# A change to a kernel

A Trainium2 kernel in Tile for eight cores. Each change is traced through the code before it is run; then its result is given, and at the end why.

## The inputs

From the reference program:

~~~python
kernel_name = 'mk_flamingo_gated_d1_seqx_r4_231fa4'
~~~

The reference program's inputs, by name, type and shape, before any split over the cores:

~~~text
x: bfloat16 [8, 512, 256]
ctx_1024: bfloat16 [8, 512, 256]
g_xattn: bfloat16 [1]
g_ffn: bfloat16 [1]
L0_xattn_Wq: bfloat16 [256, 256]
L0_xattn_Wkv: bfloat16 [256, 512]
L0_xattn_Wout: bfloat16 [256, 256]
L0_xattn_bout: bfloat16 [256]
L0_ffn_w_red: bfloat16 [256, 16]
L0_ffn_wg: bfloat16 [8, 16]
L0_ffn_w1: bfloat16 [8, 256, 1024]
L0_ffn_b1: bfloat16 [8, 1024]
L0_ffn_w2: bfloat16 [8, 1024, 256]
L0_ffn_b2: bfloat16 [8, 256]
~~~

## The kernel

This version passes the check below.

~~~python
import concourse.bass as bass
import concourse.tile as tile
from concourse import mybir
from concourse.libnrt import PhysicalAddress
from concourse.replica_groups import get_dma_mask_from_physical, logical_to_physical_core_id
F32 = mybir.dt.float32
BF = mybir.dt.bfloat16
F16 = mybir.dt.float16
I32 = mybir.dt.int32
ALU = mybir.AluOpType
ACTF = mybir.ActivationFunctionType
AX = mybir.AxisListType
ENG = mybir.EngineType
GROUP = [list(range(8))]
SAFE = 75.0
class Meter:
    def __init__(self, engine, cost):
        self.engine, self.cost, self.t = engine, cost, 0.0
    def __getattr__(self, name):
        call = getattr(self.engine, name)
        if name in ("shape_register", "move_shape"):
            return call
        def metered(*a, **k):
            self.t += self.cost(a, k)
            return call(*a, **k)
        return metered
def free_size(ap):
    if not hasattr(ap, "shape"):
        return 64
    n = 1
    for d in ap.shape[1:]:
        n *= d
    return n
def dve_us(a, k):
    out = k.get("out", a[0] if a else None)
    return (100 + 0.7 * max(free_size(x) for x in [out, k.get("in_", out), k.get("in0", out)])) / 960
def pe_us(a, k):
    return max(0.025, free_size(k.get("rhs", a[0] if a else None)) / 1950 + 0.003)
def input_shard_spec():
    b = (("core_a", "core_b", "hbm"), None, None)
    return {"x": b, "ctx_1024": b}
def kernel(tc, ins, outs):
    nc = tc.nc
    V, S, G, T = Meter(nc.vector, dve_us), nc.scalar, nc.gpsimd, Meter(nc.tensor, pe_us)
    x_d = ins["x"].rearrange("o (j p) d -> p (o j) d", p=128)
    c_d = ins["ctx_1024"].rearrange("o (j p) d -> p (o j) d", p=128)
    from contextlib import ExitStack
    with ExitStack() as st:
        man = st.enter_context(ExitStack())
        man.enter_context(tc.manual_schedule(engines={ENG.PE, ENG.Activation, ENG.DVE, ENG.Pool}))
        cst = st.enter_context(tc.tile_pool(name="cst", bufs=1))
        wk = st.enter_context(tc.tile_pool(name="wk", bufs=1))
        psx = st.enter_context(ExitStack())
        ps = psx.enter_context(tc.tile_pool(name="ps", bufs=2, space=bass.MemoryType.PSUM))
        def big(name, dt=F32, shape=(128, 2, 512)):
            return ps.tile(list(shape), dt, name=name, tag="big", bufs=2)
        def one(name, dt=F32, shape=(128, 512)):
            return ps.tile(list(shape), dt, name=name, tag="one", bufs=3)
        x_sb = cst.tile([128, 4, 256], BF, name="x_sb")
        c_sb = cst.tile([128, 4, 256], BF, name="c_sb")
        wkv = cst.tile([128, 2, 512], BF, name="wkv")
        wq = cst.tile([128, 2, 256], BF, name="wq")
        wo = cst.tile([128, 2, 256], BF, name="wo")
        wred = cst.tile([128, 2, 16], BF, name="wred")
        wg = cst.tile([8, 16], BF, name="wg")
        b1 = cst.tile([128, 1024], BF, name="b1")
        b2 = cst.tile([128, 256], BF, name="b2")
        bo = cst.tile([128, 256], BF, name="bo")
        gx = cst.tile([128, 2], BF, name="gx")
        w1 = cst.tile([128, 8, 2, 1024], BF, name="w1")
        w2 = cst.tile([128, 8, 8, 256], BF, name="w2")
        nc.sync.dma_start(out=x_sb[:], in_=x_d)
        nc.scalar.dma_start(out=c_sb[:], in_=c_d)
        nc.sync.dma_start(out=wq[:], in_=ins["L0_xattn_Wq"][:, :].rearrange("(k p) f -> p k f", p=128))
        nc.scalar.dma_start(out=wkv[:], in_=ins["L0_xattn_Wkv"][:, :].rearrange("(k p) f -> p k f", p=128))
        zz = wk.tile([128, 512], BF, name="zz")
        V.memset(zz[:], 0.0)
        idb = cst.tile([128, 128], BF, name="idb")
        V.memset(idb[:], 1.0)
        G.affine_select(out=idb[:], in_=idb[:], pattern=[[-1, 128]], compare_op=ALU.is_equal, fill=0.0, base=0, channel_multiplier=1)
        mhalf = cst.tile([128, 4], F32, name="mhalf")
        V.memset(mhalf[:], -0.5)
        warm = wk.tile([128, 1], F32, name="warm")
        S.activation(warm[:], mhalf[:, 0:1], ACTF.Exp)
        hme = cst.tile([128, 8, 128], BF, name="hme")
        V.memset(hme[:], 1.0)
        G.affine_select(out=hme[:], in_=hme[:], pattern=[[-16, 8], [0, 128]], compare_op=ALU.is_ge, fill=0.0, base=0, channel_multiplier=1)
        G.affine_select(out=hme[:], in_=hme[:], pattern=[[16, 8], [0, 128]], compare_op=ALU.is_ge, fill=0.0, base=15, channel_multiplier=-1)
        vaug = cst.tile([128, 8, 16, 17], BF, name="vaug")
        V.memset(vaug[:, :, :, 16:17], 1.0)
        every = cst.tile([128, 4, 8, 256], BF, name="every")
        cc = st.enter_context(tc.collective(replica_groups=GROUP, shared_outs=[every[:]], sems=4))
        cT = cst.tile([128, 2, 512], BF, name="cT")
        xT = cst.tile([128, 2, 512], BF, name="xT")
        xn = cst.tile([128, 4, 256], BF, name="xn")
        kT = cst.tile([128, 2, 1024], BF, name="kT")
        qT = cst.tile([128, 2, 512], BF, name="qT")
        QE = {}
        mv4 = wk.tile([128, 4, 2], F32, name="mv4")
        st4 = wk.tile([128, 4, 6], F32, name="st4")
        rs4 = wk.tile([128, 4], F32, name="rs4")
        def ln1_stats(a, b):
            for j in range(a, b):
                V.bn_stats(out=st4[:, j], in_=x_sb[:, j])
            for j in range(a, b):
                V.bn_aggr(out=mv4[:, j], in_=st4[:, j])
            V.tensor_scalar(out=rs4[:, a:b], in0=mv4[:, a:b, 1], scalar1=1e-5, scalar2=None, op0=ALU.add)
            G.tensor_tensor(out=rs4[:, a:b], in0=rs4[:, a:b], in1=mhalf[:, a:b], op=ALU.pow)
        def ln1_norm(a, b):
            for j in range(a, b):
                V.tensor_scalar(out=xn[:, j], in0=x_sb[:, j], scalar1=mv4[:, j, 0:1], scalar2=rs4[:, j:j + 1], op0=ALU.subtract, op1=ALU.mult)
        def ln1_T(a, b):
            n = 128 * (b - a)
            p = one("ptx", BF, (128, 2, n))
            for j in range(a, b):
                for k in range(2):
                    T.transpose(p[:, k, 128 * (j - a):128 * (j - a) + 128], xn[:, j, 128 * k:128 * k + 128], idb[:])
            V.tensor_copy(xT[:, :, 128 * a:128 * b], p[:])
        def proj(dst, w, col, src, eng):
            n = src.shape[-1]
            p = one("pp")
            for k in range(2):
                T.matmul(p[:, 0:n], lhsT=w[:, k, col:col + 128], rhs=src[:, k], start=k == 0, stop=k == 1)
            if eng is S:
                S.copy(dst, p[:, 0:n])
            else:
                V.tensor_copy(dst, p[:, 0:n])
        def vproj(src, base, j0, m):
            p = one("pv")
            for jj in range(m):
                for k in range(2):
                    T.matmul(p[:, 256 * jj:256 * jj + 256], lhsT=src[:, k, 128 * (j0 + jj):128 * (j0 + jj) + 128], rhs=wkv[:, k, 256:512],
                             start=jj == 0 and k == 0, stop=k == 1, skip_group_check=True)
            V.tensor_copy(vaug[:, base:base + m, :, 0:16], p[:, 0:256 * m].rearrange("p (a h d) -> p a h d", a=m, h=16))
        def expand(t):
            QE[t] = cst.tile([128, 2, 8, 128], BF, name="QE", tag="QE", bufs=2)
            for hf in range(2):
                V.tensor_tensor(
                    out=QE[t][:, hf],
                    in0=qT[:, hf, 128 * t:128 * t + 128].unsqueeze(1).to_broadcast([128, 8, 128]),
                    in1=hme[:],
                    op=ALU.mult,
                )
                yield
        def busy(n):
            pf = big("pf")
            for i in range(n):
                T.matmul(pf[:, 0], lhsT=zz[:, 0:128], rhs=zz[:], start=True, stop=True)
        busy(6)
        pt = big("pt", BF, (128, 2, 512))
        for j in range(4):
            for k in range(2):
                T.transpose(pt[:, k, 128 * j:128 * j + 128], c_sb[:, j, 128 * k:128 * k + 128], idb[:])
        for k in range(2):
            S.copy(cT[:, k], pt[:, k])
        px = big("px", BF, (128, 4, 2, 128))
        xr = wk.tile([128, 4, 2, 128], BF, name="xr")
        for j in range(4):
            for k in range(2):
                T.transpose(px[:, j, k], x_sb[:, j, 128 * k:128 * k + 128], idb[:])
        S.copy(xr[:, 0:2], px[:, 0:2])
        ln1_stats(0, 1)
        ln1_norm(0, 1)
        ln1_T(0, 1)
        ln1_stats(1, 4)
        proj(kT[:, 0, 0:512], wkv, 0, cT, S)
        for hf in range(2):
            proj(qT[:, hf, 0:128], wq, 128 * hf, xT[:, :, 0:128], V)
        S.copy(xr[:, 2:4], px[:, 2:4])
        proj(kT[:, 1, 0:512], wkv, 128, cT, S)
        for _ in expand(0):
            pass
        ln1_norm(1, 4)
        def prologue_rest():
            vproj(cT, 0, 0, 2)
            ln1_T(1, 4)
            yield
            for hf in range(2):
                proj(kT[:, hf, 512:640], wkv, 128 * hf, xT[:, :, 0:128], V)
            vproj(xT, 4, 0, 1)
            yield
            vproj(cT, 2, 2, 2)
            yield
            for hf in range(2):
                proj(qT[:, hf, 128:512], wq, 128 * hf, xT[:, :, 128:512], V)
            yield
            yield from expand(1)
            for hf in range(2):
                proj(kT[:, hf, 640:1024], wkv, 128 * hf, xT[:, :, 128:512], V)
            yield
            vproj(xT, 5, 1, 1)
            vproj(xT, 6, 2, 2)
        G.memset(b1[:], 0.0)
        G.memset(b2[:], 0.0)
        nc.sync.dma_start(out=wred[:], in_=ins["L0_ffn_w_red"][:, :].rearrange("(k p) f -> p k f", p=128))
        nc.sync.dma_start(out=wg[:], in_=ins["L0_ffn_wg"][:, :])
        nc.sync.dma_start(out=gx[:, 0:1], in_=ins["g_xattn"][:].partition_broadcast(128))
        nc.sync.dma_start(out=gx[:, 1:2], in_=ins["g_ffn"][:].partition_broadcast(128))
        nc.sync.dma_start(out=bo[:], in_=ins["L0_xattn_bout"][:].partition_broadcast(128))
        nc.sync.dma_start(out=wo[:], in_=ins["L0_xattn_Wout"][:, :].rearrange("(k p) f -> p k f", p=128))
        nc.sync.dma_start(out=b1[0:8, :], in_=ins["L0_ffn_b1"][:, :])
        nc.sync.dma_start(out=b2[0:8, :], in_=ins["L0_ffn_b2"][:, :])
        for e in range(8):
            nc.sync.dma_start(out=w1[:, e], in_=ins["L0_ffn_w1"][e].rearrange("(k p) f -> p k f", p=128))
            nc.sync.dma_start(out=w2[:, e], in_=ins["L0_ffn_w2"][e].rearrange("(k p) f -> p k f", p=128))
        idf = cst.tile([128, 128], F32, name="idf")
        idh = cst.tile([128, 128], F16, name="idh")
        G.memset(idf[:], 1.0)
        G.affine_select(out=idf[:], in_=idf[:], pattern=[[-1, 128]], compare_op=ALU.is_equal, fill=0.0, base=0, channel_multiplier=1)
        V.tensor_copy(idh[:], idb[:])
        ones = cst.tile([128, 128], BF, name="ones")
        G.memset(ones[:], 1.0)
        ut = cst.tile([128, 128], BF, name="ut")
        G.affine_select(out=ut[:], in_=ones[:], pattern=[[1, 128]], compare_op=ALU.is_gt, fill=0.0, base=0, channel_multiplier=-1)
        iota = cst.tile([128, 384], F16, name="iota")
        G.iota(iota[:], pattern=[[1, 384]], base=0, channel_multiplier=0, allow_small_or_imprecise_dtypes=True)
        pid4 = cst.tile([128, 4], F32, name="pid4")
        G.iota(pid4[:], pattern=[[128, 4]], base=0, channel_multiplier=1, allow_small_or_imprecise_dtypes=True)
        io8 = cst.tile([128, 8], F32, name="io8")
        G.iota(io8[:], pattern=[[1, 8]], base=0, channel_multiplier=0, allow_small_or_imprecise_dtypes=True)
        ec = cst.tile([128, 8], F32, name="ec")
        G.memset(ec[:], 2.718281828459045)
        attn_slow = cst.tile([128, 4, 256], BF, name="attn_slow")
        G.memset(attn_slow[:], 0.0)
        flag_box = []
        def bound():
            sq = wk.tile([128, 4096], BF, name="sq", tag="hT", bufs=2)
            sqq = sq[:, 0:1024].rearrange("p (h t) -> p h t", h=2)
            sqk = sq[:, 1024:3072].rearrange("p (h t) -> p h t", h=2)
            for hf in range(2):
                V.tensor_tensor(out=sqk[:, hf], in0=kT[:, hf], in1=kT[:, hf], op=ALU.mult)
                V.tensor_tensor(out=sqq[:, hf], in0=qT[:, hf], in1=qT[:, hf], op=ALU.mult)
                yield
            yield
            pn = one("pn")
            n = 0
            for hf in range(2):
                for src, m in ((sqq, 4), (sqk, 8)):
                    for j in range(m):
                        c = (hf * 4 + j) * 8 if src is sqq else 64 + (hf * 8 + j) * 8
                        if n == 12:
                            yield
                        T.matmul(pn[:, c:c + 8], lhsT=src[:, hf, 128 * j:128 * j + 128], rhs=hme[:, :, 0], start=n == 0, stop=True, skip_group_check=True)
                        n += 1
            mx2 = wk.tile([128, 2], F32, name="mx2")
            V.reduce_max(out=mx2[:, 0:1], in_=pn[:, 0:64], axis=AX.X)
            V.reduce_max(out=mx2[:, 1:2], in_=pn[:, 64:192], axis=AX.X)
            yield
            pm = one("pm")
            for i in range(2):
                T.transpose(pm[0:1, 128 * i:128 * i + 128], mx2[:, i:i + 1], idf[:])
            mxa = wk.tile([1, 2], F32, name="mxa")
            V.reduce_max(out=mxa[:], in_=pm[0:1, 0:256].rearrange("p (a b) -> p a b", a=2), axis=AX.X)
            fl = wk.tile([1, 1], F32, name="fl")
            V.tensor_tensor(out=fl[:], in0=mxa[:, 0:1], in1=mxa[:, 1:2], op=ALU.mult)
            flb = wk.tile([128, 1], BF, name="flb")
            V.memset(flb[:], 0.0)
            V.tensor_scalar(out=flb[0:1, :], in0=fl[:], scalar1=(SAFE * 4.0) ** 2, scalar2=None, op0=ALU.is_gt)
            yield
            yield
            pf = one("pf")
            T.matmul(pf[:, 0:1], lhsT=ones[:], rhs=flb[:], start=True, stop=True)
            flag = wk.tile([128, 1], I32, name="flag")
            V.tensor_copy(flag[:], pf[:, 0:1])
            yield
            flag_box.append(flag)
        tg = wk.tile([128, 2], F32, name="tg")
        S.activation(tg[:], gx[:], ACTF.Tanh)
        x1 = cst.tile([128, 4, 256], F32, name="x1")
        gc = cst.tile([128, 2, 9], F32, name="gc")
        gcs = cst.tile([128, 2, 2, 9], BF, name="gcs")
        wgo = cst.tile([128, 2, 2, 9], BF, name="wgo")
        base9 = cst.tile([128, 4, 9], F32, name="base9")
        def gating_weights():
            for j in range(4):
                V.scalar_tensor_tensor(out=x1[:, j], in0=bo[:], scalar=tg[:, 0:1], in1=x_sb[:, j], op0=ALU.mult, op1=ALU.add)
            pc = one("pc")
            for k in range(2):
                T.matmul(pc[:, 0:16], lhsT=ones[:], rhs=wred[:, k, :], start=k == 0, stop=k == 1)
            yield
            csum = wk.tile([128, 16], F32, name="csum")
            V.tensor_scalar(out=csum[:], in0=pc[:, 0:16], scalar1=1.0 / 256, scalar2=None, op0=ALU.mult)
            wrc = wk.tile([128, 2, 16], F32, name="wrc")
            for k in range(2):
                V.tensor_tensor(out=wrc[:, k], in0=wred[:, k], in1=csum[:], op=ALU.subtract)
            wgf = wk.tile([8, 16], F32, name="wgf")
            wsq = wk.tile([8, 16], F32, name="wsq")
            wss = wk.tile([8, 1], F32, name="wss")
            half8 = wk.tile([8, 1], F32, name="half8")
            V.memset(half8[:], 0.5)
            V.tensor_copy(wgf[:], wg[:])
            V.tensor_tensor(out=wsq[:], in0=wgf[:], in1=wgf[:], op=ALU.mult)
            V.reduce_sum(out=wss[:], in_=wsq[:], axis=AX.X)
            G.tensor_tensor(out=wss[:], in0=wss[:], in1=half8[:], op=ALU.pow)
            yield
            yield
            V.tensor_scalar(out=wss[:], in0=wss[:], scalar1=1e-4, scalar2=None, op0=ALU.max)
            V.reciprocal(out=wss[:], in_=wss[:])
            V.tensor_scalar(out=wgf[:], in0=wgf[:], scalar1=wss[:], scalar2=None, op0=ALU.mult)
            yield
            pw = one("pw")
            T.transpose(pw[0:16, 0:8], wgf[:], idf[0:8, 0:8])
            for k in range(2):
                T.transpose(pw[0:16, 128 + 128 * k:256 + 128 * k], wrc[:, k], idf[:])
            yield
            wgT = wk.tile([16, 384], F32, name="wgT")
            V.tensor_copy(wgT[:, 0:8], pw[0:16, 0:8])
            V.tensor_copy(wgT[:, 128:384], pw[0:16, 128:384])
            yield
            pg = one("pg")
            V.memset(gc[:, :, 8:9], 1.0 / 256)
            for k in range(2):
                T.matmul(pg[:, 8 * k:8 * k + 8], lhsT=wgT[:, 128 + 128 * k:256 + 128 * k], rhs=wgT[:, 0:8], start=k == 0, stop=True, skip_group_check=True)
            yield
            V.tensor_copy(gc[:, :, 0:8], pg[:, 0:16].rearrange("p (k e) -> p k e", k=2))
            V.tensor_copy(gcs[:, 0], gc[:])
            V.tensor_tensor(out=gcs[:, 1], in0=gc[:], in1=gcs[:, 0], op=ALU.subtract)
            pwo = one("pwo", BF, (128, 3, 256))
            for k in range(2):
                T.transpose(pwo[:, 2, 128 * k:128 * k + 128], bo[:, 128 * k:128 * k + 128], idb[:])
            for ko in range(2):
                for ki in range(2):
                    T.transpose(pwo[:, ko, 128 * ki:128 * ki + 128], wo[:, ki, 128 * ko:128 * ko + 128], idb[:])
            woT = wk.tile([128, 2, 256], BF, name="woT")
            V.tensor_copy(woT[:], pwo[:, 0:2])
            boT = wk.tile([128, 2, 128], BF, name="boT")
            V.tensor_copy(boT[:], pwo[:, 2].rearrange("p (k t) -> p k t", k=2))
            yield
            yield
            pwg = one("pwg")
            n = 0
            for ki in range(2):
                for ko in range(2):
                    for w in range(2):
                        T.matmul(pwg[:, 16 * ki:16 * ki + 9], lhsT=woT[:, ko, 128 * ki:128 * ki + 128], rhs=gcs[:, w, ko], start=n == 0, stop=n % 4 == 3, skip_group_check=True)
                        n += 1
            wgo_f = wk.tile([128, 2, 9], F32, name="wgo_f")
            V.tensor_scalar(out=wgo_f[:], in0=pwg[:, 0:32].rearrange("p (k e) -> p k e", k=2)[:, :, 0:9], scalar1=tg[:, 0:1], scalar2=None, op0=ALU.mult)
            V.tensor_copy(wgo[:, 0], wgo_f[:])
            V.tensor_tensor(out=wgo[:, 1], in0=wgo_f[:], in1=wgo[:, 0], op=ALU.subtract)
            pl = one("pl", F32, (128, 5, 16))
            for j in range(5):
                for k in range(2):
                    for w in range(2):
                        T.matmul(pl[:, j, 0:9], lhsT=xr[:, j, k] if j < 4 else boT[:, k], rhs=gcs[:, w, k],
                                 start=j + k + w == 0, stop=k + w == 2, skip_group_check=True)
                if j == 2:
                    yield
            bb9 = wk.tile([128, 9], F32, name="bb9")
            V.tensor_scalar(out=bb9[:], in0=pl[:, 4, 0:9], scalar1=tg[:, 0:1], scalar2=None, op0=ALU.mult)
            V.tensor_tensor(out=base9[:], in0=pl[:, 0:4, 0:9], in1=bb9[:].unsqueeze(1).to_broadcast([128, 4, 9]), op=ALU.add)
        xn2 = cst.tile([128, 4, 256], BF, name="xn2")
        ol = cst.tile([128, 4, 16], BF, name="ol")
        sc = cst.tile([128, 4], F32, name="sc")
        ohT = cst.tile([128, 512], BF, name="ohT")
        G.memset(ohT[:], 0.0)
        mis = ps.tile([128, 6, 8], F32, name="mis", tag="mis", bufs=1)
        XA = cst.tile([128, 2, 768], BF, name="XA")
        G.memset(XA[:, :, 384:768], 0.0)
        XB = cst.tile([128, 2, 256], BF, name="XB")
        G.memset(XB[:, :, 128:256], 0.0)
        YRs = [cst.tile([128, 2, 512], BF, name=f"YR{i}") for i in range(2)]
        for t in YRs:
            G.memset(t[:], 0.0)
        XR = cst.tile([128, 8, 2, 512], BF, name="XR")
        why = "counts and prefix counts of the 512 local tokens, made by this program"
        def load_regs(src, engines, lo, hi):
            _, v = nc.values_load_multi_w_load_instructions(src, engines=engines, min_val=lo, max_val=hi, skip_runtime_bounds_check_because=why)
            return v
        pos = cst.tile([128, 4], F32, name="pos")
        def slots(p_, j, dst):
            junk = wk.tile([128, 8], F32, name="junk", tag="junk", bufs=2)
            V.scalar_tensor_tensor(out=junk[:], in0=p_, scalar=1.0, in1=ol[:, j, 0:8], op0=ALU.mult, op1=ALU.mult, accum_out=dst)
        def post_a(qt, po):
            rc = wk.tile([128, 16, 1], F32, name="rc", tag="rc", bufs=2)
            V.reciprocal(out=rc[:], in_=po[:, :, 16:17])
            at = wk.tile([128, 256], BF, name="at", tag="at", bufs=2)
            V.tensor_tensor(out=at[:].rearrange("p (h d) -> p h d", h=16), in0=po[:, :, 0:16], in1=rc[:].to_broadcast([128, 16, 16]), op=ALU.mult)
            return at
        def post_b(qt, at, box):
            V.copy_predicated(at[:], flag_box[0][:].to_broadcast([128, 256]), attn_slow[:, qt, :])
            yield
            if qt == 3:
                busy(3)
            pa = one("pa", BF, (128, 2, 128))
            for k in range(2):
                T.transpose(pa[:, k, :], at[:, 128 * k:128 * k + 128], idb[:])
            aT = wk.tile([128, 2, 128], BF, name="aT", tag="aT", bufs=2)
            V.tensor_copy(aT[:], pa[:])
            yield
            if qt == 3:
                busy(1)
            pl = one("pl2")
            n = 0
            for k in range(2):
                for w in range(2):
                    T.matmul(pl[:, 0:9], lhsT=aT[:, k, :], rhs=wgo[:, w, k], start=n == 0, stop=n == 3)
                    n += 1
            pw2 = one("pw2")
            for k in range(2):
                T.matmul(pw2[:, 0:256], lhsT=aT[:, k, :], rhs=wo[:, k, :], start=k == 0, stop=k == 1)
            lg = wk.tile([128, 9], F32, name="lg", tag="lg", bufs=2)
            V.tensor_tensor(out=lg[:], in0=pl[:, 0:9], in1=base9[:, qt], op=ALU.add)
            m8 = wk.tile([128, 8], F32, name="m8", tag="m8", bufs=2)
            V.max(out=m8[:], in_=lg[:, 0:8])
            V.scalar_tensor_tensor(out=x1[:, qt], in0=pw2[:, 0:256], scalar=tg[:, 0:1], in1=x1[:, qt], op0=ALU.mult, op1=ALU.add)
            ix = wk.tile([128, 8], mybir.dt.uint32, name="ix", tag="ix", bufs=2)
            V.max_index(out=ix[:], in_max=m8[:], in_values=lg[:, 0:8])
            st6 = wk.tile([128, 6], F32, name="st6", tag="st6", bufs=2)
            V.bn_stats(out=st6[:], in_=x1[:, qt])
            ixf = wk.tile([128, 1], F32, name="ixf", tag="ixf", bufs=2)
            V.tensor_copy(ixf[:], ix[:, 0:1])
            mv = wk.tile([128, 2], F32, name="mv", tag="mv", bufs=2)
            V.bn_aggr(out=mv[:], in_=st6[:])
            V.tensor_scalar(out=ol[:, qt, 0:8], in0=io8[:], scalar1=ixf[:], scalar2=None, op0=ALU.is_equal)
            V.tensor_scalar(out=ol[:, qt, 8:16], in0=io8[:], scalar1=ixf[:], scalar2=None, op0=ALU.is_gt)
            rs = wk.tile([128, 1], F32, name="rs", tag="rs", bufs=2)
            V.tensor_scalar(out=rs[:], in0=mv[:, 1:2], scalar1=1e-5, scalar2=None, op0=ALU.add)
            G.tensor_tensor(out=rs[:], in0=rs[:], in1=mhalf[:, 0:1], op=ALU.pow)
            first = qt == 0
            yield
            yield
            if qt == 3:
                busy(5)
                prt = one("prt", F32, (128, 3, 8))
                T.matmul(prt[:, 0], lhsT=ut[:], rhs=ol[:, qt, 0:8], start=True, stop=False, skip_group_check=True)
                T.matmul(prt[:, 0], lhsT=ones[:], rhs=ol[:, qt, 8:16], start=False, stop=True, skip_group_check=True)
                T.matmul(prt[:, 1:3].rearrange("p a e -> p (a e)"), lhsT=ones[:], rhs=ol[:, qt], start=False, stop=True, skip_group_check=True)
                pos3 = wk.tile([128, 1], F32, name="pos3")
                slots(prt[:, 0], 3, pos3[:])
            T.matmul(mis[:, 4:6].rearrange("p a e -> p (a e)"), lhsT=ones[:], rhs=ol[:, qt], start=first, stop=qt == 3, skip_group_check=True)
            if qt == 3:
                cnt = wk.tile([1, 24], I32, name="cnt")
                V.tensor_scalar(out=cnt[:, 0:8], in0=mis[0:1, 4, :], scalar1=1.0, scalar2=None, op0=ALU.max)
                V.tensor_copy(cnt[:, 8:16], prt[0:1, 2, :])
                V.tensor_copy(cnt[:, 16:24], mis[0:1, 5, :])
                box["stB"] = load_regs(cnt[0:1, 8:16], (ENG.DVE,), 0, 128)
                box["cn"] = load_regs(cnt[0:1, 0:8], (ENG.PE, ENG.Activation), 1, 512)
            V.tensor_scalar(out=xn2[:, qt], in0=x1[:, qt], scalar1=mv[:, 0:1], scalar2=rs[:], op0=ALU.subtract, op1=ALU.mult)
            if qt == 2:
                pA = one("pA", F32, (128, 4, 8))
                for j in range(3):
                    for i in range(3):
                        T.matmul(pA[:, j], lhsT=ones[:], rhs=ol[:, i, 8:16], start=j == 0 and i == 0, stop=False, skip_group_check=True)
                    for i in range(j):
                        T.matmul(pA[:, j], lhsT=ones[:], rhs=ol[:, i, 0:8], start=False, stop=False, skip_group_check=True)
                    T.matmul(pA[:, j], lhsT=ut[:], rhs=ol[:, j, 0:8], start=False, stop=True, skip_group_check=True)
                cA = wk.tile([1, 16], I32, name="cA")
                V.tensor_copy(cA[:], mis[0:1, 4:6].rearrange("p a e -> p (a e)"))
                posA = wk.tile([128, 3], F32, name="posA")
                permA = cst.tile([128, 3, 384], BF, name="permA")
                for j in range(3):
                    slots(pA[:, j], j, posA[:, j:j + 1])
                    V.tensor_scalar(out=permA[:, j], in0=iota[:], scalar1=posA[:, j:j + 1], scalar2=None, op0=ALU.is_equal)
                yield
                yield
                for k in range(2):
                    p = one("pgat")
                    for j in range(3):
                        T.matmul(p[:, 0:384], lhsT=xn2[:, j, 128 * k:128 * k + 128], rhs=permA[:, j], start=j == 0, stop=j == 2)
                    V.tensor_copy(XA[:, k, 0:384], p[:, 0:384])
                    yield
                ra = load_regs(cA[0:1, :], (ENG.DVE,), 0, 384)
                for e in range(8):
                    V.tensor_copy(XR[:, e, :, 0:384], XA[:, :, bass.ds(ra[8 + e], 384)])
                yield
                box["offB"] = ra[0:8]
            if qt == 3:
                permB = wk.tile([128, 128], BF, name="permB")
                V.tensor_scalar(out=permB[:], in0=iota[:, 0:128], scalar1=pos3[:], scalar2=None, op0=ALU.is_equal)
                p = one("pgatB", F32, (128, 2, 128))
                for k in range(2):
                    T.matmul(p[:, k], lhsT=xn2[:, 3, 128 * k:128 * k + 128], rhs=permB[:], start=k == 0, stop=True, skip_group_check=True)
                S.copy(XB[:, :, 0:128], p[:])
                busy(2)
                box["cnt"] = cnt
                yield
            yield
            ld = wk.tile([128, 8], F32, name="ld", tag="ld", bufs=2)
            V.tensor_scalar(out=ld[:], in0=lg[:, 0:8], scalar1=m8[:, 0:1], scalar2=rs[:], op0=ALU.subtract, op1=ALU.mult)
            es = wk.tile([128, 8], F32, name="es", tag="es", bufs=2)
            G.tensor_tensor(out=es[:], in0=ec[:], in1=ld[:], op=ALU.pow)
            ss = wk.tile([128, 1], F32, name="ss", tag="ss", bufs=2)
            for _ in range(6 if qt == 3 else 2):
                yield
            V.reduce_sum(out=ss[:], in_=es[:], axis=AX.X)
            V.reciprocal(out=ss[:], in_=ss[:])
            V.tensor_tensor(out=sc[:, qt:qt + 1], in0=ss[:], in1=tg[:, 1:2], op=ALU.mult)
            yield
            for j in range(4):
                T.matmul(mis[:, j], lhsT=ones[:], rhs=ol[:, qt, 8:16], start=False, stop=False, skip_group_check=True)
                if j > qt:
                    T.matmul(mis[:, j], lhsT=ones[:], rhs=ol[:, qt, 0:8], start=False, stop=False, skip_group_check=True)
            T.matmul(mis[:, qt], lhsT=ut[:], rhs=ol[:, qt, 0:8], start=False, stop=True, skip_group_check=True)
            pot = one("pot", BF, (8, 128))
            T.transpose(pot[:], ol[:, qt, 0:8], idb[:])
            V.tensor_copy(ohT[0:8, 128 * qt:128 * qt + 128], pot[:])
        units = []
        for qt in range(4):
            kts = [0, 1, 2, 3, 4] if qt == 0 else [0, 4 + qt, 1, 2, 3] + [4 + i for i in range(qt)]
            for kt in kts:
                for hf in range(2):
                    units.append((qt, kt, hf, kt == kts[0] and hf == 0, kt == kts[-1] and hf == 1))
        prs, pos_ps, ats, box, exps = {}, {}, {}, {}, {}
        pro = prologue_rest()
        tasks = [pro]
        LAG = 3
        def step(n):
            for g in tasks[:n]:
                if next(g, tasks) is tasks:
                    tasks.remove(g)
        def finish_task(g):
            while g in tasks:
                if next(g, tasks) is tasks:
                    tasks.remove(g)
        late = {"V": 0.0, "T": 0.0}
        def paced():
            late["V"] = max(0.0, late["V"] - 0.9)
            late["T"] = max(0.0, late["T"] - 0.2)
            for g in list(tasks):
                if g is not pro and (late["V"] > 0.4 or late["T"] > 0.3):
                    break
                v0, t0 = V.t, T.t
                if next(g, tasks) is tasks:
                    tasks.remove(g)
                if g is not pro:
                    late["V"] += V.t - v0
                    late["T"] += T.t - t0
        for u in range(len(units) + LAG):
            if u < len(units):
                qt, kt, hf, first, last = units[u]
                if first and qt >= 2:
                    finish_task(exps[qt])
                sp = big("sp", F32, (128, 8, 128))
                for q4 in range(2):
                    T.matmul(sp[:, 4 * q4:4 * q4 + 4, :], lhsT=kT[:, hf, 128 * kt:128 * kt + 128],
                             rhs=QE[qt][:, hf, 4 * q4:4 * q4 + 4], start=True, stop=True)
                pr = prs[u] = wk.tile([128, 8, 128], BF, name="pr", tag="pr", bufs=5)
                S.activation(pr[:], sp[:], ACTF.Exp, scale=0.25)
                if kt == 4 + qt:
                    G.affine_select(out=pr[:], in_=pr[:], pattern=[[0, 8], [1, 128]], compare_op=ALU.is_ge, fill=0.0, base=0, channel_multiplier=-1)
                if u == len(units) - 1:
                    S.activation(warm[:], pr[:, 0, 0:1], ACTF.Gelu)
            v = u - LAG
            if v >= 0:
                qt, kt, hf, first, last = units[v]
                if first:
                    pos_ps[qt] = one("po", F32, (128, 16, 17))
                po = pos_ps[qt]
                pr = prs.pop(v)
                for h in range(8):
                    T.matmul(po[:, 8 * hf + h, :], lhsT=pr[:, h, :], rhs=vaug[:, kt, 8 * hf + h, :], start=first and h == 0,
                             stop=last, skip_group_check=True)
                if last:
                    ats[qt] = post_a(qt, po)
                    if qt > 1:
                        while qt == 3 and tasks:
                            step(1)
                        tasks.append(post_b(qt, ats[qt], box))
            if u == 3:
                gat = gating_weights()
                tasks.append(gat)
            if u == 9:
                exps[2] = expand(2)
                tasks.append(exps[2])
                bnd = bound()
                tasks.append(bnd)
            if u == 25:
                finish_task(gat)
                finish_task(bnd)
                flreg = nc.values_load(flag_box[0][0:1, 0:1], min_val=0, max_val=1)
                slow_path(tc, flreg, qT, hme, kT, vaug, attn_slow, idb, wk, one)
                exps[3] = expand(3)
                tasks.append(exps[3])
                tasks.append(post_b(0, ats[0], box))
                tasks.append(post_b(1, ats[1], box))
            paced()
            if u == 8:
                finish_task(pro)
        while tasks and "cnt" not in box:
            step(1)
        cnt, offB = box["cnt"], box["offB"]
        stB, cn = box["stB"], box["cn"]
        tr = [T.shape_register(e) for e in range(8)]
        tb = [T.shape_register(8 + e) for e in range(8)]
        ar = [S.shape_register(e) for e in range(8)]
        vr = [V.shape_register(e) for e in range(8)]
        for e in range(8):
            V.tensor_copy(XR[:, e, :, bass.ds(offB[e], 128)], XB[:, :, bass.ds(stB[e], 128)])
        for h4 in range(0, 8, 4):
            T.move_shape(tr[h4:h4 + 4], [[(1, cn[e])] for e in range(h4, h4 + 4)])
            T.move_shape(tb[h4:h4 + 4], [[(0, cn[e])] for e in range(h4, h4 + 4)])
            S.move_shape(ar[h4:h4 + 4], [[(1, cn[e]), (512, 2)] for e in range(h4, h4 + 4)])
        cnv = load_regs(cnt[0:1, 0:8], (ENG.DVE,), 1, 512)
        for h4 in range(0, 8, 4):
            V.move_shape(vr[h4:h4 + 4], [[(1, cnv[e])] for e in range(h4, h4 + 4)])
        starts = load_regs(cnt[0:1, 16:24], (ENG.DVE,), 0, 512)
        YT = cst.tile([128, 2, 1024], BF, name="YT")
        hTs, yps = {}, {}
        def up(e, f2):
            if f2 == 0:
                hTs[e] = wk.tile([128, 8, 512], BF, name="hT", tag="hT", bufs=2)
            hp = big("hp")
            for ff in range(2):
                ft = 2 * f2 + ff
                o = hp[:, ff, :].shape_from_register(tr[e])
                T.matmul(o, lhsT=b1[:, 128 * ft:128 * ft + 128], rhs=idb[:, e:e + 1].to_broadcast([128, 512]).shape_from_register(tb[e]), start=True, stop=False)
                for k in range(2):
                    T.matmul(o, lhsT=w1[:, e, k, 128 * ft:128 * ft + 128],
                             rhs=XR[:, e, k].shape_from_register(tr[e]), start=False, stop=k == 1)
            S.activation(hTs[e][:, 2 * f2:2 * f2 + 2, :].shape_from_register(ar[e]), hp[:].shape_from_register(ar[e]), ACTF.Gelu)
        def down(e, f2):
            d = f2 // 2
            if f2 % 2 == 0:
                yps[e, d] = one("yp")
            yp = yps[e, d]
            o = yp[:].shape_from_register(tr[e])
            for ft in range(4 * (f2 % 2), 4 * (f2 % 2) + 4):
                T.matmul(o, lhsT=w2[:, e, ft, 128 * d:128 * d + 128], rhs=hTs[e][:, ft, :].shape_from_register(tr[e]), start=ft == 0, stop=ft == 7)
            if f2 % 2:
                V.tensor_copy(YRs[e % 2][:, d].shape_from_register(vr[e]), yp[:].shape_from_register(vr[e]))
            if f2 == 3:
                V.tensor_copy(YT[:, :, bass.ds(starts[e], 512)], YRs[e % 2][:])
        permT = cst.tile([128, 4, 512], BF, name="permT")
        def way_back():
            posh = wk.tile([128, 4], F16, name="posh")
            for j in range(4):
                slots(mis[:, j], j, pos[:, j:j + 1])
            V.tensor_copy(posh[:], pos[:])
            yield
            yield
            yield
            pb = one("pb")
            for j in range(4):
                T.matmul(pb[:, 128 * j:128 * j + 128], lhsT=posh[:, j:j + 1].to_broadcast([128, 128]), rhs=idh[:], start=j == 0, stop=True, skip_group_check=True)
            yield
            pbs = wk.tile([128, 512], F16, name="pbs")
            V.tensor_copy(pbs[:], pb[:])
            for s in range(4):
                V.tensor_scalar(out=permT[:, s], in0=pbs[:], scalar1=pid4[:, s:s + 1], scalar2=None, op0=ALU.is_equal)
                yield
            for j in range(4):
                p = one("pb2")
                T.matmul(p[:, 0:256], lhsT=ohT[:, 128 * j:128 * j + 128], rhs=b2[:], start=True, stop=True)
                V.scalar_tensor_tensor(out=x1[:, j], in0=p[:, 0:256], scalar=sc[:, j:j + 1], in1=x1[:, j], op0=ALU.mult, op1=ALU.add)
                yield
        tasks.append(way_back())
        for f2 in range(4):
            up(0, f2)
        for e in range(8):
            for f2 in range(4):
                if e < 7:
                    up(e + 1, f2)
                down(e, f2)
                if e > 0:
                    step(1)
        assert not tasks
        Y = cst.tile([128, 4, 256], BF, name="Y")
        for s in range(4):
            p = big("pyt", BF, (128, 2, 128))
            for d in range(2):
                T.transpose(p[:, d, :], YT[:, d, 128 * s:128 * s + 128], idb[:])
            if s % 2:
                S.copy(Y[:, s].rearrange("p (a b) -> p a b", a=2), p[:])
            else:
                V.tensor_copy(Y[:, s].rearrange("p (a b) -> p a b", a=2), p[:])
        ob = cst.tile([128, 4, 256], BF, name="ob")
        for j in range(4):
            p = one("pz")
            for s in range(4):
                T.matmul(p[:, 0:256], lhsT=permT[:, s, 128 * j:128 * j + 128], rhs=Y[:, s], start=s == 0, stop=s == 3)
            V.scalar_tensor_tensor(out=ob[:, j], in0=p[:, 0:256], scalar=sc[:, j:j + 1], in1=x1[:, j], op0=ALU.mult, op1=ALU.add)
        man.close()
        out_v = outs[0].rearrange("r (j p) d -> p j r d", p=128)
        for arm in tc.SwitchCoreId([ENG.Pool, ENG.SP], n=256):
            rank = arm.logical % 8
            chip = arm.logical - rank
            phys = [logical_to_physical_core_id(chip + i, arm.node_id_4) for i in range(8)]
            masks = [get_dma_mask_from_physical(phys[i], phys[0]) for i in range(8)]
            if rank:
                dst = PhysicalAddress.from_phys(phys[0], node_id=arm.node_id_4)
                for j in range(4):
                    cc.remote_dma(every[:, j, rank], ob[:, j], remote_sem=cc.sems[j], pid=dst.pnc, routing_id=dst.rid, dma_engine_mask=masks[rank])
            else:
                cc.wait_entry_barrier(synchronizes=[every[:]])
                for j in range(4):
                    nc.sync.dma_start(out=out_v[:, j, 0], in_=ob[:, j])
                for j in range(4):
                    cc.wait_inc(cc.sems[j], sum(m.bit_count() for m in masks[1:]), acquire=[every[:, j]])
                    nc.sync.dma_start(out=out_v[:, j, 1:8], in_=every[:, j, 1:8])
def slow_path(tc, flreg, qT, hme, kT, vaug, attn_slow, idb, wk, one):
    nc = tc.nc
    V, S, G, T = nc.vector, nc.scalar, nc.gpsimd, nc.tensor
    o_flat = attn_slow[:].rearrange("p q d -> p (q d)")
    with tc.If(flreg, preferred_fallthrough_block=False):
        s = wk.tile([128, 2048], F32, name="slow_s", tag="hT", bufs=2)
        w = wk.tile([128, 4096], BF, name="slow_w", tag="hT", bufs=2)
        small = wk.tile([128, 4], F32, name="slow_m")
        mask, p, pT = w[:, 0:896], w[:, 1024:2048], w[:, 2048:3072]
        G.memset(mask, 0.0)
        G.affine_select(out=mask, in_=mask, pattern=[[-1, 896]], compare_op=ALU.is_ge, fill=-1e30, base=384, channel_multiplier=1)
        sp = one("slow_sp")
        pt = one("slow_pt", BF, (128, 1024))
        for hf in range(2):
            with tc.For_i(0, 8) as hh:
                with tc.For_i(0, 4) as qt:
                    V.tensor_tensor(out=w[:, 3072:3200], in0=qT[:, hf, bass.ds(qt * 128, 128)],
                                    in1=hme[:].rearrange("p h t -> p (h t)")[:, bass.ds(hh * 128, 128)], op=ALU.mult)
                    for half in range(2):
                        T.matmul(sp[:], lhsT=w[:, 3072:3200],
                                 rhs=kT[:, hf, 512 * half:512 * half + 512], start=True, stop=True)
                        if half == 0:
                            V.tensor_scalar(out=s[:, 0:512], in0=sp[:], scalar1=0.25, scalar2=None, op0=ALU.mult)
                        else:
                            V.scalar_tensor_tensor(out=s[:, 512:1024], in0=sp[:], scalar=0.25, in1=w[:, bass.ds(384 - qt * 128, 512)], op0=ALU.mult, op1=ALU.add)
                    V.reduce_max(out=small[:, 0:1], in_=s[:, 0:1024], axis=AX.X)
                    V.tensor_scalar(out=small[:, 1:2], in0=small[:, 0:1], scalar1=-1.0, scalar2=None, op0=ALU.mult)
                    S.activation(p, s[:, 0:1024], ACTF.Exp, bias=small[:, 1:2], accum_out=small[:, 2:3])
                    V.reciprocal(out=small[:, 3:4], in_=small[:, 2:3])
                    for kt in range(8):
                        T.transpose(pt[:, 128 * kt:128 * kt + 128], w[:, 1024 + 128 * kt:1152 + 128 * kt], idb[:])
                    V.tensor_copy(pT, pt[:])
                    for kt in range(8):
                        T.matmul(sp[:, 0:16], lhsT=w[:, 2048 + 128 * kt:2176 + 128 * kt],
                                 rhs=vaug[:, kt].rearrange("p h d -> p (h d)")[:, bass.ds(hf * 136 + hh * 17, 16)], start=kt == 0, stop=kt == 7)
                    V.tensor_scalar(out=o_flat[:, bass.ds(hf * 128 + hh * 16 + qt * 256, 16)], in0=sp[:, 0:16], scalar1=small[:, 3:4], scalar2=None, op0=ALU.mult)
~~~

## The check

Each version is built for the chip and then run in the instruction-level simulator with its race detector on. The run must end, and the outputs must be finite and agree with the reference within bounds. A version can fail by a data race, a semaphore race, a deadlock, NaN or inf, wrong values, a read of memory that it has not written, or a refusal by the build. The simulator fills memory that was never written with NaN and refuses most reads of bytes that still belong to an earlier tile. Tile gives a tile its slot at its first write; tiles of one tag take their slots in the order in which the code first writes them, while other ready work may be reordered; a deadlock over slots is found when the kernel is built. The race detector takes semaphore waits and drains, with what follows from them, as order. Queue order serves between TensorE's matmuls and transposes, except in the row-tile case below; on another engine it does not order a compute instruction's write after an earlier compute instruction's read, whatever the distance. It also counts as data races, when nothing orders them, two engines on one PSUM bank and 32-partition quadrant, reads included; two matmuls from different row tiles of one tiling mode into one bank and quadrant; and two Pool instructions in which different Q7 cores both read or both write the same 16 partitions, the cores being counted from each operand's start partition. A wait on an engine's compute instruction covers its earlier compute instructions. Most reads of SBUF or PSUM bytes last written under another tensor's name are refused, padding included.

## Change 1, to the kernel above

~~~diff
--- before.py
+++ after.py
@@ -399,29 +399,29 @@
             pw2 = one("pw2")
             for k in range(2):
                 T.matmul(pw2[:, 0:256], lhsT=aT[:, k, :], rhs=wo[:, k, :], start=k == 0, stop=k == 1)
-            lg = wk.tile([128, 9], F32, name="lg", tag="lg", bufs=2)
+            lg = wk.tile([128, 9], F32, name="lg", tag="lg", bufs=4)
             V.tensor_tensor(out=lg[:], in0=pl[:, 0:9], in1=base9[:, qt], op=ALU.add)
-            m8 = wk.tile([128, 8], F32, name="m8", tag="m8", bufs=2)
+            m8 = wk.tile([128, 8], F32, name="m8", tag="m8", bufs=4)
             V.max(out=m8[:], in_=lg[:, 0:8])
             V.scalar_tensor_tensor(out=x1[:, qt], in0=pw2[:, 0:256], scalar=tg[:, 0:1], in1=x1[:, qt], op0=ALU.mult, op1=ALU.add)
             ix = wk.tile([128, 8], mybir.dt.uint32, name="ix", tag="ix", bufs=2)
             V.max_index(out=ix[:], in_max=m8[:], in_values=lg[:, 0:8])
+            ixf = wk.tile([128, 1], F32, name="ixf", tag="ixf", bufs=2)
+            V.tensor_copy(ixf[:], ix[:, 0:1])
+            V.tensor_scalar(out=ol[:, qt, 0:8], in0=io8[:], scalar1=ixf[:], scalar2=None, op0=ALU.is_equal)
+            V.tensor_scalar(out=ol[:, qt, 8:16], in0=io8[:], scalar1=ixf[:], scalar2=None, op0=ALU.is_gt)
             st6 = wk.tile([128, 6], F32, name="st6", tag="st6", bufs=2)
             V.bn_stats(out=st6[:], in_=x1[:, qt])
-            ixf = wk.tile([128, 1], F32, name="ixf", tag="ixf", bufs=2)
-            V.tensor_copy(ixf[:], ix[:, 0:1])
             mv = wk.tile([128, 2], F32, name="mv", tag="mv", bufs=2)
             V.bn_aggr(out=mv[:], in_=st6[:])
-            V.tensor_scalar(out=ol[:, qt, 0:8], in0=io8[:], scalar1=ixf[:], scalar2=None, op0=ALU.is_equal)
-            V.tensor_scalar(out=ol[:, qt, 8:16], in0=io8[:], scalar1=ixf[:], scalar2=None, op0=ALU.is_gt)
-            rs = wk.tile([128, 1], F32, name="rs", tag="rs", bufs=2)
+            rs = wk.tile([128, 1], F32, name="rs", tag="rs", bufs=4)
             V.tensor_scalar(out=rs[:], in0=mv[:, 1:2], scalar1=1e-5, scalar2=None, op0=ALU.add)
             G.tensor_tensor(out=rs[:], in0=rs[:], in1=mhalf[:, 0:1], op=ALU.pow)
             first = qt == 0
             yield
             yield
             if qt == 3:
-                busy(5)
+                busy(3)
                 prt = one("prt", F32, (128, 3, 8))
                 T.matmul(prt[:, 0], lhsT=ut[:], rhs=ol[:, qt, 0:8], start=True, stop=False, skip_group_check=True)
                 T.matmul(prt[:, 0], lhsT=ones[:], rhs=ol[:, qt, 8:16], start=False, stop=True, skip_group_check=True)
@@ -475,13 +475,14 @@
                 busy(2)
                 box["cnt"] = cnt
                 yield
-            yield
-            ld = wk.tile([128, 8], F32, name="ld", tag="ld", bufs=2)
+            scores.append(score(qt, lg, m8, rs))
+        def score(qt, lg, m8, rs):
+            ld = wk.tile([128, 8], F32, name="ld", tag="ld", bufs=4)
             V.tensor_scalar(out=ld[:], in0=lg[:, 0:8], scalar1=m8[:, 0:1], scalar2=rs[:], op0=ALU.subtract, op1=ALU.mult)
-            es = wk.tile([128, 8], F32, name="es", tag="es", bufs=2)
+            es = wk.tile([128, 8], F32, name="es", tag="es", bufs=4)
             G.tensor_tensor(out=es[:], in0=ec[:], in1=ld[:], op=ALU.pow)
-            ss = wk.tile([128, 1], F32, name="ss", tag="ss", bufs=2)
-            for _ in range(6 if qt == 3 else 2):
+            ss = wk.tile([128, 1], F32, name="ss", tag="ss", bufs=4)
+            for _ in range(6 if qt >= 2 else 2):
                 yield
             V.reduce_sum(out=ss[:], in_=es[:], axis=AX.X)
             V.reciprocal(out=ss[:], in_=ss[:])
@@ -501,7 +502,8 @@
             for kt in kts:
                 for hf in range(2):
                     units.append((qt, kt, hf, kt == kts[0] and hf == 0, kt == kts[-1] and hf == 1))
-        prs, pos_ps, ats, box, exps = {}, {}, {}, {}, {}
+        scores = []
+        prs, pos_ps, ats, box, exps, posts = {}, {}, {}, {}, {}, {}
         pro = prologue_rest()
         tasks = [pro]
         LAG = 3
@@ -554,31 +556,38 @@
                 if last:
                     ats[qt] = post_a(qt, po)
                     if qt > 1:
-                        while qt == 3 and tasks:
-                            step(1)
-                        tasks.append(post_b(qt, ats[qt], box))
-            if u == 3:
+                        if qt == 3:
+                            finish_task(posts[2])
+                        posts[qt] = post_b(qt, ats[qt], box)
+                        tasks.insert(0, posts[qt])
+            if u == 7:
                 gat = gating_weights()
                 tasks.append(gat)
-            if u == 9:
+            if u == 10:
                 exps[2] = expand(2)
                 tasks.append(exps[2])
                 bnd = bound()
                 tasks.append(bnd)
-            if u == 25:
+            if u == 23:
+                exps[3] = expand(3)
+                tasks.append(exps[3])
+            if u == 29:
                 finish_task(gat)
                 finish_task(bnd)
                 flreg = nc.values_load(flag_box[0][0:1, 0:1], min_val=0, max_val=1)
                 slow_path(tc, flreg, qT, hme, kT, vaug, attn_slow, idb, wk, one)
-                exps[3] = expand(3)
-                tasks.append(exps[3])
-                tasks.append(post_b(0, ats[0], box))
-                tasks.append(post_b(1, ats[1], box))
+                for t in range(2):
+                    posts[t] = post_b(t, ats[t], box)
+                    tasks.append(posts[t])
             paced()
+            if not any(g in tasks for g in posts.values()):
+                tasks += scores
+                scores.clear()
             if u == 8:
                 finish_task(pro)
-        while tasks and "cnt" not in box:
+        while "cnt" not in box:
             step(1)
+        tasks += scores
         cnt, offB = box["cnt"], box["offB"]
         stB, cn = box["stB"], box["cn"]
         tr = [T.shape_register(e) for e in range(8)]
~~~

### Trace

1. The diff, hunk by hunk.
- `post_b`, first part: tags `lg`, `m8`, `rs` go from 2 to 4 slots. The `ixf` copy and both `ol[:, qt]` writes move ahead of `bn_stats`. `busy(5)` becomes `busy(3)`.
- `post_b`, tail: one `yield` is removed. The softmax, `sc`, `mis[:, j]`, `pot` and `ohT` work moves to a generator `score(qt, lg, m8, rs)`, which `scores.append(...)` parks in a list. `ld`, `es`, `ss` get 4 slots, and the wait becomes 6 yields for qt >= 2.
- Set-up: `scores = []` and a dict `posts`.
- Main loop: posts 2 and 3 are inserted at the front of `tasks`. Gating starts at u 7, `expand(2)`/`bound` at 10, `expand(3)` at 23, slow path and posts 0 and 1 at 29. `tasks += scores; scores.clear()` runs when no post is in `tasks`.
- After the loop: `while "cnt" not in box: step(1)`, then `tasks += scores`.

2. The reorder of `ol`. `ix` is written by `max_index`, then `ixf` from `ix`, then `ol` from `ixf`; all three still follow their producer, and `bn_stats` reads only `x1`. Nothing is read early.

3. Unit numbers. qt 0 has 5 key tiles, so units 0 to 9; qt 1 has 6, units 10 to 21; qt 2 has 7, units 22 to 35; qt 3 has 8, units 36 to 51. With `LAG = 3`, `last` for qt 2 comes at u 38 and for qt 3 at u 54, the loop's last trip.

4. Does an early `expand` overwrite a `QE` slot still needed? `QE` has 2 slots. `expand(2)` starts at u 10 and QE[0] was last read in unit 9. `expand(3)` starts at u 23 and QE[1] was last read in unit 21. `finish_task(exps[qt])` at u 22 and 36 completes them before use, so the slots are safe.

5. Can tag `one` (3 banks) run out? `po` holds one bank. Gating holds at most one across a yield (`pc`, `pw`, `pg` or `pl`), and `bound` at most one (`pn`). That is 3, with the prologue finished at u 8, before `bound` starts at u 10. Posts take `pl2` and `pw2` together, but begin at u 29 after `finish_task(gat)` and `finish_task(bnd)`. The slow path needs two beside `po`. No cycle appears.

6. Can post 2, placed in front, pass posts 0 and 1? `mis[:, 4:6]` starts at qt 0 with `start=first`, and post 2 reads `mis` into `cA` and `ol[:, 0..2]` into `pA`. A post reaches its `mis` matmul on its fifth `next`. Its third step costs about 2 us on V, against a drain of 0.9 per unit. By hand: post 0 takes step 1 at u 29, step 2 at u 30, step 3 at u 31, step 4 at u 33, step 5 near u 35; post 1 reaches step 5 near u 37. Should `expand(3)` still be ahead at u 29, this slips by about two units, to u 39 or 40, while post 2 begins at u 38 and needs five paced steps of its own, the third again costing about 2 us. The order 0, 1, 2 holds on this estimate, as does the reuse of `mv`, `aT` and `at` with 2 slots.

7. Scores 0 and 1. Once posts 0 and 1 are out of `tasks`, `tasks += scores` adds them, or does so after post 2 ends. Their `start=False` matmuls into `mis[:, j]` follow the `first_mm` of post 0, which cleared the bank's bits; the Trainium skill's PSUM page states that a later matmul without that flag overwrites where the bit is clear and adds where it is set. The scores' operands `lg`, `m8`, `rs` have 4 slots for 4 query tiles, so none is recycled.

8. Score 2. At u 54 `finish_task(posts[2])` guarantees that post 2 has ended, so its score is already in `tasks` or is picked up by the `tasks += scores` after the loop.

9. Score 3, by hand. Post 3 is inserted at index 0 at u 54. `paced()` may move it one step, then `while "cnt" not in box: step(1)` drives index 0, which is post 3. In the qt 3 block the kept lines are `box["cnt"] = cnt` and then `yield`, and only after that yield comes `scores.append(score(qt, lg, m8, rs))`. So the step that sets `cnt` leaves post 3 suspended before the append. The loop ends, and `tasks += scores` copies whatever is in `scores` then: at most earlier scores, not score 3.

10. Does anything add score 3 later? Post 3 stays in `tasks`. In the expert loop `step(1)` at e = 1, f2 = 0 resumes it; it appends score 3 to `scores`, ends and is removed. `tasks += scores` copied elements rather than binding the lists together, and no later printed line touches `scores`. Score 3 is never advanced. `assert not tasks` does not notice: one step for post 3, about eight for score 2 if left, and thirteen for `way_back` fit in the 28 steps.

11. What is left unwritten. `V.tensor_tensor(out=sc[:, qt:qt + 1], ...)` sits in `score`, so `sc[:, 3:4]` has no writer; `sc` comes from `cst` with no memset. `ohT[:, 384:512]` stays at the memset 0. `mis[:, 0:4]` lacks the qt 3 contributions, so positions are wrong but finite.

12. First read of the gap. In `way_back` the trip j = 3 runs `V.scalar_tensor_tensor(out=x1[:, 3], in0=p[:, 0:256], scalar=sc[:, 3:4], ...)`. `p` is 0 there, and 0 times the NaN fill is NaN; `x1[:, 3]` becomes NaN. The final `ob[:, 3]` uses the same scalar and reaches the output. The bytes belong to `sc` itself, the only tile of its tag, so they are not another tile's leftovers; the fill surfaces as NaN.

13. Weighing. Slots, banks and post order close. The lost score 3 is decided while the program is traced, on every schedule, and outranks the wrong `mis` positions, which are finite. The forecast is NaN through `sc[:, 3]`; a report as a never-written read is the nearest alternative.

Verdict before the run: it produces NaN or inf (chance of passing: 4 in 100).

### Result

The version read memory that it had not written, or went out of bounds.

~~~text
concourse.bass_interp.WorkerFailure: Worker process crashed during simulation: 1 (exit code 1), 2 (exit code 1), 3 (exit code 1), 4 (exit code 1), 5 (exit code 1), 6 (exit code 1), 7 (exit code 1), 8 (exit code 1)
Worker 1 raised RuntimeError: Attempt to read data for sbuf tensor sc_272 (id: 53) accessed memory that's uninitialized
(The other workers' errors are in this exception's `raised`, and on stderr.)
~~~

## Trying a fix

Steps 9 to 12 already hold this fault: `sc_272` is the tile `sc`, whose column 3 has no writer because score 3 is parked after `tasks += scores`. A repair must collect score 3, and must also fit its eight steps before `assert not tasks`.

~~~diff
--- before.py
+++ after.py
@@ -588,4 +588,5 @@
         while "cnt" not in box:
             step(1)
+        finish_task(posts[3])
         tasks += scores
         cnt, offB = box["cnt"], box["offB"]
@@ -663,4 +664,5 @@
                 down(e, f2)
                 if e > 0:
+                    step(1)
                     step(1)
         assert not tasks
~~~

Finishing `posts[3]` emits no instruction; it only appends score 3 before the list is copied. Scores 2 and 3 take eight steps each and `way_back` thirteen, 29 against the old 28, and 37 if scores 0 and 1 remain. Two front-first steps per trip give 56 and keep every score ahead of `way_back`. The closer spacing still leaves a bank of `one` free. A hidden race in the new order is the remaining risk, judged small. Chance of passing: 84 in 100.

The patched version passed the check.

The pass bears out that score 3 had been left out, and the patch cures that by running it. It gives up spacing: the six yields in `score` and the three in `way_back` now span half the trips of the expert loop. The second `step(1)` rests on the count of 29, which holds if score 2 is wholly left at the loop's end; no run tested that hunk alone, nor was the patched version run on a chip.

## Why change 1 failed

The rule that decides the case is the check's: a VectorE instruction's read of SBUF memory that the version has not written is refused.

In the original kernel the `yield` after `box["cnt"] = cnt` was harmless, because the softmax work was the rest of `post_b`, which stayed in `tasks` ahead of `way_back`.

A chip would be harmed (not run): by the code, the expert output of each core's last 128 tokens would be scaled by whatever `sc` held, and the prefix counts in `mis` would lack qt 3.

The trace in hindsight. The cause was reached, but the predicted outcome was not. Steps 9 to 11 decided it and hold. Step 12 is false where it says "the fill surfaces as NaN", and step 13 repeats it with "The forecast is NaN through `sc[:, 3]`": the simulator refused the read as "uninitialized", so the run never delivered a NaN in `ob`. The refusal of unwritten memory stood in the check's text. The missing qt 3 terms of `mis[:, 0:4]` and the zeros in `ohT` share the cause and are gone from the patched version. The count in step 10 fits only because score 3 is lost: with score 2 wholly left, adding score 3's eight steps to its 22 makes 30, or 29 once post 3 is finished before the expert loop, beside 28. The order estimate in step 6 was made by hand, and the results do not settle its unit numbers. Its figure of about 2 us on V for a post's third step is too high: summed by `dve_us`, that step's ten V calls come to about 1.45 us.

To carry over. When the tail of a generator is moved into a second generator that is queued by an append, check that the append is reached before the list is copied into the task queue, above all where a loop stops on a flag set before a `yield`. Then recount the steps that the queue needs against those that the later loop gives. A VectorE instruction's first read of SBUF bytes with no writer is to be forecast here as a refused read, not as NaN.
